# A change to a kernel

A Trainium2 kernel in Tile. Each change is traced through the code before it is run; then its result is given, and at the end why.

## The kernel

This version passes the check below. Parts that the changes do not touch are left out, as marked.

~~~python
from collections import deque
from contextlib import ExitStack, nullcontext
import concourse.bass as bass
import concourse.tile as tile
from concourse import mybir
from concourse.masks import make_identity
from concourse._compat import with_exitstack
F32 = mybir.dt.float32
F32R = mybir.dt.float32r
BF16 = mybir.dt.bfloat16
I32 = mybir.dt.int32
F8W = mybir.dt.float8e5
AF = mybir.ActivationFunctionType
OP = mybir.AluOpType
AX = mybir.AxisListType
P = 128
H = 8
HD = 16
G = 2
J = 4
SLOT = 32
EPS = 1e-5
MASKED = -1e30
FLOOR = -1e29
NEG_SLOPE = 0.2
SOON = 120
LANES = 4
FIRST = 1
AT = {"xP": (4, 6), "proj": (5, 7, 9, 11, 17, 19), "post": (13, 15, 17, 18, 21, 22, 22, 23, 24, 25, 27, 29, 31, 35, 38, 40)}
AT_V_LAST = (9, 11, 17, 19, 20, 21)
AT_FIRST = (12, 14, 16, 18, 20, 22)
T_AT = 22
STACK_AT = 24
AT_END = {3: (12, 21, 22, 24, 25, 26, 27, 28, 30, 31), 2: (8, 9, 13, 14, 15, 16, 17, 18, 20, 21)}
AHEAD = 4
BOTH_ON_DVE = (3, 7, 8, 15, 23, 24, 26, 28, 30, 31)
TILES = {"w": 8, "x": LANES + 1, "last": 2}
BLOCKED = -57344.0
LOW_BITS = 507307272.0
HIGH_BITS = 1621981420.0
LAYER = ["Wq", "Wk", "Wv", "Wo", "bo", "ln1_g", "ln1_b", "W1", "b1", "W2", "b2", "ln2_g", "ln2_b"]
LAST = ["W", "a_src", "a_dst", "ln_gamma", "ln_beta"]
def rows_of(v, n=P):
    return bass.AP(tensor=v.tensor, offset=v.offset, ap=[[0, n], [1, v.shape[0]]])
def gnn_stack(tc: tile.TileContext, a: dict, out: bass.AP):
    nc = tc.nc
    with tc.tile_pool(name="flag", bufs=1) as fp:
        flag = fp.tile([1, 1], I32, name="flag")
        fast_path(tc, a, out, flag)
        bad = nc.values_load(flag[0:1, 0:1], min_val=0, max_val=1024)
        with tc.If(bad > 0):
            general_path(tc, a, out)
def load_layer(nc, queue, pool, a, l, names, raw=None):
    w = {}
    for n in names:
        src = a[f"L{l}_gnn_{n}"]
        if n in ("Wq", "Wk"):
            t = pool.tile([P, src.shape[1]], F32, name=f"{n}{l}")
            if raw is not None:
                queue.dma_start(raw[n], src)
                nc.vector.tensor_copy(t.rearrange("p (g j d) -> p j g d", g=G, j=J),
                                      raw[n].rearrange("p (j g d) -> p j g d", g=G, j=J))
            for g in range(G if raw is None else 0):
                queue.dma_start(t.rearrange("p (g j d) -> p g j d", g=G, j=J)[:, g],
                                src.rearrange("i (j g d) -> i g j d", g=G, j=J)[:, g])
        elif n == "b1":
            t = pool.tile([P, src.shape[0] // P], F32, name=f"{n}{l}")
            queue.dma_start(t, src.rearrange("(f p) -> p f", p=P))
        elif n == "W2":
            t = pool.tile([P, src.shape[0] // P, src.shape[1]], F32, name=f"{n}{l}")
            queue.dma_start(t, src.rearrange("(f p) d -> p f d", p=P))
        elif len(src.shape) == 2:
            t = pool.tile([P, src.shape[1]], F32, name=f"{n}{l}")
            queue.dma_start(t, src)
        else:
            t = pool.tile([P, src.shape[0]], F32, name=f"{n}{l}")
            queue.dma_start(t, rows_of(src))
        w[n] = t
    return w
def layer_norm(nc, work, half_neg, r, gain, bias):
    _, NT, D = r.shape
    st = work.tile([P, NT, 6], F32, tag="st", name="st", bufs=2)
    mv = work.tile([P, NT, 2], F32, tag="mv", name="mv", bufs=2)
    rs = work.tile([P, NT], F32, tag="rs", name="rs", bufs=2)
    for t in range(NT):
        nc.vector.bn_stats(st[:, t, :], r[:, t, :])
    for t in range(NT):
        nc.vector.bn_aggr(mv[:, t, :], st[:, t, :])
    nc.vector.tensor_scalar(rs, mv[:, :, 1], EPS, None, op0=OP.add)
    nc.gpsimd.tensor_tensor(rs, rs, half_neg, OP.pow)
    for t in range(NT):
        nc.vector.tensor_scalar(r[:, t, :], r[:, t, :], mv[:, t, 0:1], rs[:, t:t + 1],
                                op0=OP.subtract, op1=OP.mult)
    nc.gpsimd.tensor_mul(r, r, gain[:, None, :].to_broadcast([P, NT, D]))
    nc.gpsimd.tensor_add(r, r, bias[:, None, :].to_broadcast([P, NT, D]))
@with_exitstack
def fast_path(ctx: ExitStack, tc: tile.TileContext, a: dict, out: bass.AP, flag):
    nc = tc.nc
    x_dram, adj = a["x"], a["adj"]
    B, N, D = x_dram.shape
    NT = N // P
    NH = N // 512
    L = 3
    FF = a["L0_gnn_W1"].shape[1]
    NF = FF // P
    const = ctx.enter_context(tc.tile_pool(name="const", bufs=1))
    work = ctx.enter_context(tc.tile_pool(name="work", bufs=1))
    psum = ctx.enter_context(tc.tile_pool(name="psum", bufs=1, space=bass.MemoryType.PSUM))
    dram = ctx.enter_context(tc.tile_pool(name="dram", bufs=1, space=bass.MemoryType.DRAM))
    def slot(dtype=F32):
        return psum.tile([P, N], dtype, tag="s", name="s", bufs=3)
    def bank():
        if head[0] or tail[0]:
            return slot()[:, :512]
        return psum.tile([P, 512], F32, tag="t", name="t", bufs=1)
    head, tail = [True], [False]
    def half_tile(name):
        return work.tile([P, 512], F32, tag="w", name=name, bufs=TILES["w"])
    def e_tile():
        return work.tile([P, J, 512], F32, tag="e", name="e", bufs=5)
    def edge_tile(dtype=F32):
        return work.tile([P, N], dtype, tag="ee", name="ee", bufs=2)
    def tokens(v):
        return v.rearrange("(h j t e) d -> j e h t d", h=2, j=4, t=4)
    def load_x(b):
        t = work.tile([P, NT, D], F32, tag="x", name="x", bufs=TILES["x"])
        for j in range(4):
            queue = nc.scalar if b == 0 and j % 2 else nc.sync
            for h in range(2):
                queue.dma_start(t[j * SLOT:(j + 1) * SLOT, 4 * h:4 * h + 4], tokens(x_dram[b])[j][:, h])
        return t
    assert B % LANES == 0 and NT == 8 and D == H * HD == P and N == 2 * 512
    state = {("x", 0): load_x(0)}
    raw = {n: work.tile([P, D], F32, tag="row", name=n, bufs=2) for n in ("Wk", "Wq")}
    W = [load_layer(nc, nc.sync, const, a, 0, ("Wk", "Wq"), raw)]
    W[0].update(load_layer(nc, nc.scalar, const, a, 0, ("Wv", "bo")))
    def fetch(b):
        def run():
            state["x", b] = load_x(b)
        return run
    identf = const.tile([P, P], F32)
    make_identity(nc, identf)
    identb = const.tile([P, P], BF16)
    nc.vector.tensor_copy(identb, identf)
    half_neg = const.tile([P, NT], F32)
    nc.gpsimd.memset(half_neg, -0.5)
    ones = const.tile([P, 1], F32)
    nc.gpsimd.memset(ones, 1.0)
    blocked = const.tile([P, 1], F32)
    nc.gpsimd.memset(blocked, BLOCKED)
    chk = const.tile([P, 2, B * (L + 1)], F32)
    mask01 = const.tile([P, NT, N], F8W)
    mask_add = const.tile([P, NT, N], F8W)
    rows_in = []
    for t in range(NT):
        if t < 5:
            ai = work.tile([P, 2, N], I32, tag="e", name="ai", bufs=5)
# ... lines 158 to 160 left out
        else:
            ai = work.tile([P, N], I32, tag="Wk", name="ai", bufs=4)
            ab = work.tile([P, N], BF16, tag="Wq", name="ab", bufs=4)
        rows_in.append((ai, ab))
    def load_rows(ts):
        for t in ts:
            nc.sync.dma_start(rows_in[t][0], adj[t * P:(t + 1) * P, :])
    def neighbours(t):
        ai, ab = rows_in[t]
        nc.vector.tensor_scalar(ab, ai, 0.0, None, op0=OP.not_equal)
    def mask_rows(t):
        ab = rows_in[t][1]
        ps = slot(BF16)
        for k in range(NT):
            nc.tensor.transpose(ps[:, k * P:(k + 1) * P], ab[:, k * P:(k + 1) * P], identb)
        return ps
    def masks(t, ps):
        psv = ps.rearrange("p (k q) -> p k q", q=P)
        nc.vector.tensor_copy(mask01[:, :, t * P:(t + 1) * P], psv, saturate=False)
        nc.scalar.activation(mask_add[:, :, t * P:(t + 1) * P], psv, AF.Identity, scale=-BLOCKED, bias=blocked,
                             saturate=False)
    def norm_weights(queue, l):
        for n in ("ln1_g", "ln1_b", "ln2_g", "ln2_b"):
            t = const.tile([P, 1], F32, name=f"{n}c{l}")
            queue.dma_start(t, a[f"L{l}_gnn_{n}"].rearrange("(p o) -> p o", o=1))
            W[l][n + "c"] = t
    def add_bias(queue, n, l, m, k):
        t = work.tile([P, D], F32, tag="row", name="row", bufs=2)
        queue.dma_start(t, rows_of(a[f"L{l}_gnn_{n}"]))
        nc.gpsimd.tensor_add(W[k][m], W[k][m], t)
    def first_weights():
        W[0].update(load_layer(nc, nc.sync, const, a, 0, ("Wo", "b2", "W1", "b1", "W2", "ln1_g", "ln2_g")))
        norm_weights(nc.sync, 0)
    wl = {}
    w_nodes = const.tile([P, D + 2], F32)
    ln2_b_last = const.tile([P, D], F32)
    def other_weights(l):
        if l < L:
            W.append(load_layer(nc, nc.sync, const, a, l, [n for n in LAYER if n not in ("ln1_b", "ln2_b")]))
            norm_weights(nc.sync, l)
            return
        nc.sync.dma_start(ln2_b_last, rows_of(a[f"L{L - 1}_gnn_ln2_b"]))
        for n in LAST:
            src = a[f"L3_gnn_{n}"]
# ... lines 205 to 207 left out
            elif n in ("a_src", "a_dst"):
                t = const.tile([P, 1], F32, name=n)
                nc.sync.dma_start(t, src.rearrange("(p o) -> p o", o=1))
            else:
                t = const.tile([P, D], F32, name=n)
                nc.sync.dma_start(t, rows_of(src))
            wl[n] = t
    def biases(l):
        if l:
            add_bias(nc.sync, "ln2_b", l - 1, "bo", l)
        add_bias(nc.sync, "ln1_b", l, "b2", l)
    def last_weights(a2):
        nc.vector.tensor_copy(a2[:, 0:1], wl["a_src"])
        nc.vector.tensor_copy(a2[:, 1:2], wl["a_dst"])
        ps = bank()
        nc.tensor.transpose(ps[:, :P], w_nodes[:, :D], identf)
        w3t = work.tile([P, P], F32, tag="row", name="w3t", bufs=2)
        nc.vector.tensor_copy(w3t, ps[:, :P])
        return w3t
    def last_columns(a2, w3t):
        ps = bank()
        nc.tensor.matmul(ps[:, :2], w3t, a2, start=True, stop=True)
        nc.vector.tensor_copy(w_nodes[:, D:], ps[:, :2])
    def fold_norms(l):
# ... lines 232 to 238 left out
        if l:
            t = const.tile([P, 3], F32, name=f"bqkv{l}")
# ... lines 241 to 245 left out
        if l:
            w["bvs"] = work.tile([P, P], F32, tag="row", name="bvs", bufs=2)
            nc.vector.tensor_copy(w["bvs"], w["bWv"].to_broadcast([P, P]))
    def fold_bias(l):
        ps = bank()
        nc.tensor.matmul(ps[:, :P], W[l]["bvs"], W[l]["Wo"], start=True, stop=True)
        nc.vector.tensor_add(W[l]["bo"], W[l]["bo"], ps[:, :P])
    def at_last():
        a2 = const.tile([P, 2], F32)
        w3t = []
        return [lambda: w3t.append(last_weights(a2)), lambda: last_columns(a2, w3t.pop())]
# ... lines 257 to 262 left out
    for i in range(2):
        t = const.tile([P, NT, H, HD + 1], F32, name=f"v{i}")
        nc.gpsimd.memset(t, 1.0)
        v_bufs.append(t)
    def soon():
        return nullcontext() if head[0] else tc.high_priority(offset=SOON)
    def xt_tile(name):
        return work.tile([P, 2, 512], F32, tag="xt", name=name, bufs=2)
    def transpose_half(dst, src, h, gain=None, bias=None):
        ps = bank()
        for t in range(4):
            nc.tensor.transpose(ps[:, t * P:(t + 1) * P], src[:, 4 * h + t, :], identf)
        dv, pv = dst.rearrange("p (j t e) -> p t j e", j=4, t=4), ps.rearrange("p (t j e) -> p t j e", j=4, t=4)
        with soon():
            if gain is None:
                nc.scalar.copy(dv, pv)
            else:
                nc.scalar.activation(dv, pv, AF.Identity, scale=gain, bias=bias)
    def send_half(src, h):
        xb = work.tile([P, 4, P], F32, tag="xb", name="xb", bufs=2)
        with tc.issue_after(behind["dve"]):
            nc.vector.transpose(xb.rearrange("p k (t e) -> p t k e", e=SLOT),
                                src[:, 4 * h:4 * h + 4, :].rearrange("p t (k e) -> p t k e", e=SLOT))
        d = dram.tile([P, 4, P], F32, tag="tr", name="tr", bufs=4)
        for j in range(4):
            nc.sync.dma_start(d.rearrange("(k e) j c -> e k j c", k=4)[:, :, j], xb[j * SLOT:(j + 1) * SLOT])
        return d
    def moved(dst, src):
        s = {}
        def send(h):
            def run():
                s[h] = send_half(src(), h)
            return run
        def get(h):
            def run():
                nc.sync.dma_start(dst()[:, h], s[h].rearrange("p j c -> p (j c)"))
            return run
        return [(2, send(0), "*"), (1, get(0), "*"), (3, send(1), "*"), (1, get(1), "*")]
    def by_columns(dst, lhsT, rhs, start=True, stop=True):
        for j in range(0, P, SLOT):
            cols = lhsT[:, j // SLOT, :] if len(lhsT.shape) == 3 else lhsT[:, j:j + SLOT]
            nc.tensor.matmul(dst[j:j + SLOT, :], cols, rhs, start=start, stop=stop)
    def by_slots(v):
        return v.rearrange("p (j t e) -> p t j e", j=4, t=4)
    def v3(ps):
        return ps.rearrange("p (t d) -> p t d", d=D)
    def rows(v, n=NT):
        return v[:, None, :].to_broadcast([P, n, D])
    def project(lhs, rhs, h, out, slots=True):
        ps = bank()
        for t in range(4):
            for f in range(len(lhs)):
                by_columns(ps[:, t * P:(t + 1) * P],
                           by_slots(lhs[f])[:, t] if slots else lhs[f][:, t * P:(t + 1) * P], rhs[f],
                           start=(f == 0), stop=(f == len(lhs) - 1))
        out(slice(4 * h, 4 * h + 4), ps)
    def with_stats(x):
        return (x, work.tile([P, NT, 6], F32, tag="st", name="st", bufs=4),
                work.tile([P, NT, 2], F32, tag="mv", name="mv", bufs=4))
    def stats(n, ts):
        z, st, mv = n
        for t in range(ts.start, ts.stop):
            nc.vector.bn_stats(st[:, t, :], z[:, t, :])
        for t in range(ts.start, ts.stop):
            nc.vector.bn_aggr(mv[:, t, :], st[:, t, :])
    def add_and_stats(n):
        def out(ts, ps):
            with soon():
                nc.vector.tensor_add(n[0][:, ts, :], v3(ps), n[0][:, ts, :])
            stats(n, ts)
        return out
    def normalise(n, ts):
        scalars(n, ts)
        subtract_scale(n, ts)
    def scalars(n, ts):
        mv = n[2]
        m, v = mv[:, ts, 0], mv[:, ts, 1]
        nc.gpsimd.tensor_scalar(m, m, -1.0, None, op0=OP.mult)
        nc.gpsimd.tensor_scalar(v, v, EPS, None, op0=OP.add)
        nc.gpsimd.tensor_tensor(v, v, half_neg[:, ts], OP.pow)
    def subtract_scale(n, ts):
        z, _, mv = n
        for t in range(ts.start, ts.stop):
            nc.gpsimd.tensor_scalar(z[:, t, :], z[:, t, :], mv[:, t, 0:1], mv[:, t, 1:2], op0=OP.add, op1=OP.mult)
    def scale_shift(z, gain, bias):
        n = z.shape[1]
        nc.gpsimd.tensor_mul(z, z, rows(gain, n))
        nc.gpsimd.tensor_add(z, z, rows(bias, n))
    checks = [0]
    def check_range(r):
        for k, op in enumerate((OP.min, OP.max)):
            nc.vector.tensor_reduce(chk[:, k, checks[0]:checks[0] + 1].bitcast(I32), r.bitcast(I32), AX.X, op)
        checks[0] += 1
    def proj_tasks(m, v_last=False):
        b, l = blocks[m]
        w = W[l]
        def split(n, h):
            def run():
                if h == 0:
                    state[n, m] = [work.tile([P, N], F32R, tag="hl", name=i, bufs=4) for i in ("hi", "lo")]
                hi, lo = state[n, m]
                c = slice(h * 512, (h + 1) * 512)
                ps = bank()
                need_if(("xT", m))
                need_if(("xP", m))
                by_columns(ps, w[n], state["xT", m][:, h])
                with soon():
                    if l == 0:
                        nc.scalar.copy(hi[:, c], ps)
                        low[now[0]] = nc.vector.tensor_sub(lo[:, c], ps, hi[:, c].bitcast(F32)).ins
                    else:
                        b = w["b" + n]
                        nc.scalar.activation(hi[:, c], ps, AF.Identity, scale=1.0, bias=b)
                        low[now[0]] = nc.vector.scalar_tensor_tensor(lo[:, c], ps, b, hi[:, c].bitcast(F32), op0=OP.add,
                                                                     op1=OP.subtract).ins
            return run
        def v(h):
            def out(ts, ps):
                with soon():
                    nc.scalar.copy(v_bufs[m % 2][:, ts].rearrange("p t h s -> p (t h) s")[:, :, :HD],
                                   ps.rearrange("p (m d) -> p m d", d=HD))
            def run():
                need_if(("xT", m))
                need_if(("xP", m))
                project([state["xT", m][:, h]], [w["Wv"]], h, out, slots=False)
            return run
        pieces = [split("Wk", 0), split("Wk", 1), split("Wq", 0), split("Wq", 1)]
        pieces = pieces + [v(0), v(1)] if v_last else [v(0), v(1)] + pieces
        return [(2, f, "") for f in pieces]
    def transpose_x(m, by_dma=True):
        b, l = blocks[m]
        x, xT = state["x", b], xt_tile("xT")
        state["xT", m] = xT
        if by_dma:
            put(moved(lambda: xT, lambda: x), ("xT", m))
        elif m == 0:
            for h in range(2):
                transpose_half(xT[:, h], x, h)
        else:
            put([(0, lambda: transpose_half(xT[:, 0], x, 0), ""), (0, lambda: transpose_half(xT[:, 1], x, 1), "")],
                ("xP", m), first=True)
        def scale():
            with tc.issue_after(behind["pool"]) if m else nullcontext():
                nc.gpsimd.tensor_mul(x, x, rows(W[l - 1]["ln2_g"]))
        def shift():
            with tc.issue_after(behind["pool"]) if m else nullcontext():
                nc.gpsimd.tensor_add(x, x, rows(W[l]["bo"]))
        if m:
            put(([(6, scale, "*")] if l else []) + [(2 if l else 6, shift, "*")], ("shifted", m))
        else:
            shift()
    behind, low = {}, {}
    def stack(m, g):
        for pp in range(2):
            for n, order in (("Wk", (0, 1, 0, 1)), ("Wq", (0, 0, 1, 1))):
                t = work.tile([P, N], F32R, tag=n, name=n, bufs=4)
                r0 = (g * J + 2 * pp) * HD
                for i, part in enumerate(order):
                    behind["stack"] = nc.sync.dma_start(t[i:P:4, :].bitcast(F32), state[n, m][part][r0:r0 + 2 * HD, :].bitcast(F32)).ins
                state[n, g, pp] = t
    def score_step(step):
# ... lines 424 to 426 left out
        for pp in range(2):
            q, k = state["Wq", g, pp], state["Wk", g, pp]
            ps = slot()
            for r in range(2):
                nc.tensor.matmul(ps[:, r * 512:(r + 1) * 512], k[64 * r:64 * r + 64, kt * P:(kt + 1) * P],
                                 q[64 * r:64 * r + 64, q0:q0 + 512], start=True, stop=True)
            ev = e[:, 2 * pp:2 * pp + 2, :]
            psv = ps.rearrange("p (r q) -> p r q", q=512)
            both = now[0] % (4 * NT) in BOTH_ON_DVE
            on_pool = pp == 0 and not both
            m = (mask01 if on_pool else mask_add)[:, kt, q0:q0 + 512][:, None, :].to_broadcast([P, 2, 512])
            if on_pool:
                nc.scalar.activation(ev, psv, AF.Exp, scale=HD ** -0.5)
                behind["pool"] = nc.gpsimd.tensor_mul(ev, ev, m).ins
            else:
                with tc.issue_after(low[now[0] - 2]) if now[0] - 2 in low and not head[0] else nullcontext():
                    behind["dve"] = nc.vector.tensor_add(ev, psv, m).ins
                masked.append((2 * step_no[0] + pp + (not both), ev))
        step_no[0] += 1
        exponentials()
        return e
    masked, step_no = [], [0]
    def exponentials(n=None):
        while masked and (n is not None or masked[0][0] < 2 * step_no[0] - 1):
            _, ev = masked.pop(0)
            nc.scalar.activation(ev, ev, AF.Exp, scale=HD ** -0.5)
    def av_step(step, e, acc, first, last):
        m, g, qh, kt = step
        for j in range(J):
            nc.tensor.matmul(acc[j * SLOT:j * SLOT + HD + 1, :], v_bufs[m % 2][:, kt, 2 * j + g, :], e[:, j, :],
                             start=first, stop=last)
    def finish(g, qh, acc):
        def run():
            if g == 0 and qh == 0:
                state["A"] = work.tile([P, 2, 16, G, HD], F32, tag="A", name="A", bufs=1)
                state["recs"] = work.tile([P, G, 2, 16], F32, tag="recs", name="recs", bufs=2)
            tt = work.tile([P, 16, SLOT], F32, tag="tt", name="tt", bufs=1)
            with soon(), tc.issue_after(behind["dve"]) if not tail[0] else nullcontext():
                nc.vector.transpose(tt.rearrange("p a b -> p (a b)"), acc)
            rec = state["recs"][:, g, qh, :]
            with soon():
                nc.vector.reciprocal(rec, tt[:, :, HD])
                nc.gpsimd.tensor_mul(state["A"][:, qh, :, g, :], tt[:, :, :HD],
                                     rec[:, :, None].to_broadcast([P, 16, HD]))
        return run
    def post_tasks(m, quick=False):
        b, l = blocks[m]
        w = W[l]
        s = {}
        att, recs = state["A"], state["recs"]
        def gather(h):
            def run():
                s["aT", h] = half_tile("aT")
                nc.vector.transpose(s["aT", h], att[:, h].rearrange("p k g d -> p (k g d)"))
                if h == 1:
                    check_range(recs.rearrange("p g h k -> p (g h k)"))
            return run
        def out_proj(h):
            def run():
                if h == 0:
                    need_if(("shifted", m))
                    s["n1"] = with_stats(state["x", b])
                project([s["aT", h]], [w["Wo"]], h, add_and_stats(s["n1"]))
                normalise(s["n1"], slice(4 * h, 4 * h + 4))
            return run
        def x1t(h, alone=False):
            def run():
                x1 = s["n1"][0]
                if h == 0:
                    s["x1T"] = xt_tile("x1T")
                transpose_half(s["x1T"][:, h], x1, h)
                if alone:
                    scale_shift(x1[:, 4 * h:4 * h + 4, :], w["ln1_g"], w["b2"])
                elif h == 1:
                    scale_shift(x1, w["ln1_g"], w["b2"])
            return run
        def x1_by(op, v):
            def run():
                with tc.issue_after(behind["pool"]):
                    op(s["n1"][0], s["n1"][0], rows(w[v]))
            return run
        def normed(ts):
            def run():
                with tc.issue_after(behind["pool"]):
                    if ts.start == 0:
                        scalars(s["n2"], slice(0, NT))
                    subtract_scale(s["n2"], ts)
            return run
        def ffn1(f, h):
            def run():
                s["h", f, h] = half_tile("hT")
                ps = bank()
                by_columns(ps, w["W1"][:, f * P:(f + 1) * P], s["x1T"][:, h])
                with soon():
                    nc.scalar.activation(s["h", f, h], ps, AF.Relu, bias=w["b1"][:, f:f + 1], scale=1.0)
            return run
        def ffn2(h, alone=False):
            def run():
                if h == 0:
                    s["n2"] = with_stats(state["x", b])
                project([s["h", f, h] for f in range(NF)], [w["W2"][:, f, :] for f in range(NF)], h,
                        add_and_stats(s["n2"]))
                if alone:
                    normalise(s["n2"], slice(4 * h, 4 * h + 4))
            return run
        def both():
            with tc.issue_after(behind["dve"]):
                gather(0)()
                gather(1)()
        def x1():
            return s["n1"][0]
        def x1T():
            if "x1T" not in s:
                s["x1T"] = xt_tile("x1T")
            return s["x1T"]
        together = [(6, both, "+w +w *"), (1, out_proj(0), "-w"), (1, out_proj(1), "-w")]
        if quick:
            together += [(5, x1t(0), ""), (1, x1t(1), "")]
            together += [(1, ffn1(f, h), "+w") for h in range(2) for f in range(2)]
            together += [(1, ffn2(0, True), "-w -w"), (1, ffn2(1, True), "-w -w")]
        else:
            together += moved(x1T, x1)
            together += [(0, x1_by(nc.gpsimd.tensor_mul, "ln1_g"), "*"), (1, ffn1(0, 0), "+w"),
                         (0, x1_by(nc.gpsimd.tensor_add, "b2"), "*"), (1, ffn1(1, 0), "+w"), (2, ffn1(0, 1), "+w"),
                         (1, ffn1(1, 1), "+w"), (1, ffn2(0), "-w -w"), (1, ffn2(1), "-w -w"),
                         (3, normed(slice(0, 4)), "*"), (2, normed(slice(4, NT)), "*")]
        alone = [[(1, gather(h), "+w"), (1, out_proj(h), "-w"), (3, x1t(h, True), ""), (1, ffn1(0, h), "+w"),
                  (1, ffn1(1, h), "+w"), (1, ffn2(h, True), "-w -w")] for h in range(2)]
        return together, alone
    g_rows = const.tile([P, N], F32R)
    h_rows = const.tile([P, 512], F32R)
    def last_tasks(b):
        s = {}
        g0 = 32 * (b % 2)
        def xt(h):
            def run():
                w = W[L - 1]
                if h == 0:
                    s["col"] = work.tile([P, 4, NT], F32, tag="col", name="col", bufs=2)
                    s["hd"] = [work.tile([P, 4, D + 1], F32, tag="w", name="hd", bufs=TILES["w"]) for _ in range(2)]
                    s["n"] = with_stats(state["x", b])
                s["xT", h] = half_tile("xT")
                transpose_half(s["xT", h], state["x", b], h, w["ln2_gc"], w["ln2_bc"])
            return run
        def nodes(t0, t1):
            def run():
                col, ts = s["col"], slice(t0, t1)
                halves = [slice(max(t0, 4 * h), min(t1, 4 * h + 4)) for h in range(2)]
                halves = [(c, s["hd"][c.start // 4][:, c.start % 4:(c.stop - 1) % 4 + 1, :])
                          for c in halves if c.start < c.stop]
                ps = bank()
                for t in range(t0, t1):
                    by_columns(ps[:, (t - t0) * (D + 2):(t - t0 + 1) * (D + 2)],
                               s["xT", t // 4][:, t % 4 * P:(t % 4 + 1) * P], w_nodes)
                pv = ps[:, :(t1 - t0) * (D + 2)].rearrange("p (t d) -> p t d", d=D + 2)
                with soon():
                    nc.scalar.activation(col[:, 2, ts], pv[:, :, D + 1], AF.Exp, scale=NEG_SLOPE)
                    nc.scalar.activation(col[:, 0:2, ts].rearrange("p c t -> p t c"), pv[:, :, D:], AF.Exp,
                                         scale=1 - NEG_SLOPE)
                    for c, hd in halves:
                        nc.vector.tensor_mul(hd[:, :, :D], pv[:, c.start - t0:c.stop - t0, :D],
                                             col[:, 2, c, None].to_broadcast([P, c.stop - c.start, D]))
                for c, hd in halves:
                    nc.scalar.copy(hd[:, :, D], col[:, 2, c])
            return run
        def rows_gh():
            ps = bank()[:2 * NT, :P]
            nc.tensor.transpose(ps, s["col"][:, 0:2, :].rearrange("p c t -> p (c t)"), identf)
            parts = work.tile([2 * NT, 2, P], F32R, tag="parts", name="parts", bufs=1)
            with soon():
                nc.scalar.copy(parts[:, 0, :], ps)
                nc.vector.tensor_sub(parts[:, 1, :], ps, parts[:, 0, :].bitcast(F32))
            s["parts"] = parts
        def send_rows():
            parts = s["parts"]
            for r in range(2):
                queue = nc.scalar if r and b == B - 1 else nc.sync
                for i in range(4):
                    row = 64 * r + g0 + i
                    queue.dma_start(g_rows[row:row + 1, :].bitcast(F32), parts[:NT, i // 2, :].bitcast(F32))
                    queue.dma_start(h_rows[row:row + 1, :].bitcast(F32),
                                    parts[NT + 4 * r:NT + 4 * r + 4, i % 2, :].bitcast(F32))
        def edges(v):
            def run():
                e = s["e", v] = edge_tile().rearrange("p (k q) -> p k q", q=P)
                half, t = slice(v // 4 * 512, v // 4 * 512 + 512), v % 4 * SLOT
                ps = slot()
                for k in range(4):
                    for r in range(2):
                        row = slice(64 * r + g0, 64 * r + g0 + 4)
                        nc.tensor.matmul(ps[:, r * 512 + k * P:r * 512 + (k + 1) * P], h_rows[row, k * P:(k + 1) * P],
                                         g_rows[row, half].rearrange("p (j q) -> p j q", j=4)[:, :, t:t + SLOT],
                                         start=True, stop=True)
                for j in range(4):
                    q = v // 4 * 512 + j * P + t
                    nc.vector.scalar_tensor_tensor(e[:, :, j * SLOT:(j + 1) * SLOT],
                                                   ps.rearrange("p (k q) -> p k q", q=P)[:, :, j * SLOT:(j + 1) * SLOT],
                                                   1.0, mask01[:, :, q:q + SLOT], op0=OP.max, op1=OP.mult)
            return run
        def aggregate(v):
            def run():
                e, ps = s["e", v], bank()
                for t in range(NT):
                    by_columns(ps[:, :D + 1], e[:, t, :], s["hd"][t // 4][:, t % 4, :], start=(t == 0), stop=(t == NT - 1))
                nc.vector.reciprocal(s["col"][:, 3, v:v + 1], ps[:, D:D + 1])
                nc.vector.scalar_tensor_tensor(s["n"][0][:, v, :], ps[:, :D], s["col"][:, 3, v:v + 1],
                                               state["x", b][:, v, :], op0=OP.mult, op1=OP.add)
                stats(s["n"], slice(v, v + 1))
                if v % 4 == 3:
                    with tc.issue_after(behind["pool"]):
                        normalise(s["n"], slice(v - 3, v + 1))
                if v == NT - 1:
                    check_range(s["col"].rearrange("p c t -> p (c t)"))
            return run
        def by_rows(op, z, v, n=NT):
            def run():
                with tc.issue_after(behind["pool"]):
                    op(z(), z(), rows(v(), n))
            return run
        def x():
            return state["x", b]
        def y(h):
            return lambda: s["n"][0][:, 4 * h:4 * h + 4, :]
        def store(h):
            def run():
                y = s["n"][0]
                queue = nc.scalar if h and b == B - 1 else nc.sync
                for j in range(4):
                    queue.dma_start(tokens(out[b])[j][:, h], y[j * SLOT:(j + 1) * SLOT, 4 * h:4 * h + 4, :])
            return run
        def two(f, g):
            def run():
                f()
                g()
            return run
        mul, add = nc.gpsimd.tensor_mul, nc.gpsimd.tensor_add
        tasks = [(5, xt(0), "+w +last +w +w"), (1, xt(1), "+w"), (2, nodes(0, 3), ""), (2, nodes(3, 6), ""),
                 (0, by_rows(mul, x, lambda: W[L - 1]["ln2_g"]), "*"), (2, nodes(6, 8), "-w -w"),
                 (0, by_rows(add, x, lambda: ln2_b_last), "*"), (2, rows_gh, ""), (1, send_rows, "*"), (7, edges(0), "")]
        for v in range(NT - 1):
            tasks.append((2, two(edges(v + 1), aggregate(v)), ""))
            if v in (4, 6):
                tasks.append((0, by_rows((mul, add)[v // 2 - 2], y(0), lambda v=v: wl[("ln_gamma", "ln_beta")[v // 2 - 2]], 4), "*"))
        tasks += [(2, aggregate(NT - 1), ""), (2, store(0), "-last -w -w *"), (1, by_rows(mul, y(1), lambda: wl["ln_gamma"], 4), "*"),
                  (2, by_rows(add, y(1), lambda: wl["ln_beta"], 4), "*"), (3, store(1), "-x *")]
        return tasks
    blocks = [(b, l) for p in range(0, B, LANES) for l in range(L) for b in range(p, p + LANES)]
    chains = []
    done = {("fetch", b) for b in range(2)}
    now = [0]
    free = dict(TILES)
    free["x"] -= 2
    def put(tasks, mark, chain=None, first=False, table=None):
        if chain is None:
            chain = {"due": now[0], "queue": deque()}
            chains.insert(0 if first else len(chains), chain)
        for n, task in enumerate(tasks):
            at = now[0] // (4 * NT) * 4 * NT + (table or AT[mark[0]])[n] if mark[0] in AT else None
            chain["queue"].append(task + (mark if n == len(tasks) - 1 else None, at))
        return chain
    def take(chain):
        _, f, tiles, mark, _ = chain["queue"][0]
        if any(free[t[1:]] == 0 for t in tiles.split() if t[0] == "+"):
            return False
        chain["queue"].popleft()
        f()
        for t in tiles.replace("*", "").split():
            free[t[1:]] += -1 if t[0] == "+" else 1
        done.add(mark)
        chain["due"] = now[0]
        if not chain["queue"]:
            chains.remove(chain)
        return True
    def is_due(chain):
        gap, at = chain["queue"][0][0], chain["queue"][0][4]
        return now[0] >= max(chain["due"] + gap, at or 0)
    def piece():
        used = False
        for chain in sorted(chains, key=lambda c: c["queue"][0][4] is None):
            while chain["queue"] and is_due(chain):
                alone = "*" not in chain["queue"][0][2]
                if used and alone or not take(chain):
                    break
                used = used or alone
    def need(mark):
        while mark not in done:
            first = next(c for c in chains if any(q[3] == mark for q in c["queue"]))
            assert take(first) or any(take(c) for c in list(chains) if c is not first)
    def need_if(mark):
        if any(q[3] == mark for c in chains for q in c["queue"]):
            need(mark)
    with tc.manual_schedule(engines={mybir.EngineType.PE, mybir.EngineType.Activation, mybir.EngineType.DVE,
                                     mybir.EngineType.SP}):
        load_rows(range(4))
        transpose_x(0, by_dma=False)
        put(proj_tasks(0), ("proj", 0))
        need(("proj", 0))
        low.clear()
        stack(0, 0)
# ... lines 726 to 728 left out
        for t in range(5):
# ... lines 730 to 732 left out
            if 0 < t < 5:
                masks(t - 1, ps[t - 1])
    head[0] = False
    sums = psum.tile([P, 512], F32, tag="acc", name="acc", bufs=1)
    nc.vector.memset(sums, 0.0)
    waiting = deque()
# ... lines 739 to 741 left out
    def av_due(n):
        for item in [w for w in waiting if w[2] <= n]:
            step, e, _ = item
            half = step[:3]
            if half not in accs:
                if accs:
                    continue
# ... lines 749 to 756 left out
            b, l = blocks[m]
            while g == 0 and qh == 0 and last_attn:
                need(last_attn.pop())
            finish(g, qh, accs.pop(half))()
            if m == len(blocks) - 1:
                if g == G - 1:
                    if qh == 0:
                        final.append(post_tasks(m)[1])
                    put(final[0][qh], ("final", qh), first=True)
                    if qh == 1:
                        put(last_tasks(b), ("last", b), chains[0])
            elif g == G - 1 and qh == 1:
                post = post_tasks(m, len(blocks) - m in AT_END)[0]
                chain = put(post[:1], ("attn", b, l))
                put(post[1:], ("post", b, l), chain, table=AT_END.get(len(blocks) - m))
                last_attn.append(("attn", b, l))
                if l == L - 1:
                    put(last_tasks(b), ("last", b), chain)
    def source(m):
        b, l = blocks[m]
        return ("post", b, l - 1) if l else ("fetch", b)
    n = 0
    with tc.manual_schedule(engines={mybir.EngineType.PE, mybir.EngineType.Activation, mybir.EngineType.SP}):
        for m, (b, l) in enumerate(blocks):
            order = [(g, qh) for g in range(G) for qh in range(2)]
            if m in (0, len(blocks) - 1):
                order.sort(key=lambda x: x[1])
            for at, (g, qh, kt) in enumerate((g, qh, kt) for g, qh in order for kt in range(NT)):
                now[0] = n
                if at == (6 if m == 0 else 1):
                    stack(m, 1)
                if at == 0 and m + 2 < len(blocks) and blocks[m + 2][1] == 0:
                    put([(0, fetch(blocks[m + 2][0]), "+x")], ("fetch", blocks[m + 2][0]))
                if m + 1 < len(blocks):
                    if at == (9 if m == 0 else 0) and ("xT", m + 1) not in state:
                        need(source(m + 1))
                        transpose_x(m + 1, by_dma=False)
                    if at == T_AT and m + 2 < len(blocks) and source(m + 2) in done:
                        transpose_x(m + 2)
                    if at == (6 if m == 0 else 0):
                        late = any(c["queue"][-1][3] == ("xP", m + 1) for c in chains)
                        put(proj_tasks(m + 1, late), ("proj", m + 1), first=True,
                            table=AT_FIRST if m == 0 else AT_V_LAST if late else None)
                    if at == (24 if m == 0 else STACK_AT):
                        need(("proj", m + 1))
                        stack(m + 1, 0)
                step = m, g, qh, kt
                if FIRST <= n < FIRST + 4:
                    with tc.manual_schedule(engines={mybir.EngineType.DVE}):
                        e = score_step(step)
                        neighbours(4 + n - FIRST)
                        masks(4 + n - FIRST, mask_rows(4 + n - FIRST))
                else:
                    e = score_step(step)
                waiting.append((step, e, n + AHEAD))
                av_due(n)
                piece()
                for run in setup.get(n, ()):
                    run()
                n += 1
        exponentials(0)
        for n in range(n, n + 2 * AHEAD):
            now[0] = n
            av_due(n)
            piece()
        tail[0] = True
        while chains:
            now[0] += 1
            for chain in list(chains):
                if is_due(chain):
                    take(chain)
    ext = const.tile([P, 2], F32)
    ei = ext.bitcast(I32)
    nc.vector.tensor_reduce(ei[:, 0:1], chk[:, 0, :].bitcast(I32), AX.X, OP.min)
    nc.vector.tensor_reduce(ei[:, 1:2], chk[:, 1, :].bitcast(I32), AX.X, OP.max)
    bad = const.tile([P, 2], F32)
    nc.vector.tensor_scalar(bad[:, 0:1], ei[:, 0:1], LOW_BITS, None, op0=OP.is_lt)
    nc.vector.tensor_scalar(bad[:, 1:2], ei[:, 1:2], HIGH_BITS, None, op0=OP.is_gt)
    ps = bank()
    nc.tensor.matmul(ps[:1, :2], ones, bad, start=True, stop=True)
    both = const.tile([1, 2], F32)
    nc.vector.tensor_copy(both, ps[:1, :2])
    nc.vector.tensor_add(flag, both[:, 0:1], both[:, 1:2])
@with_exitstack
def general_path(ctx: ExitStack, tc: tile.TileContext, a: dict, out: bass.AP):
    nc = tc.nc
    x_dram, adj = a["x"], a["adj"]
    B, N, D = x_dram.shape
    NT = N // P
    NH = N // 512
    L = 3
    NF = a["L0_gnn_W1"].shape[1] // P
    const = ctx.enter_context(tc.tile_pool(name="gconst", bufs=1))
    work = ctx.enter_context(tc.tile_pool(name="gwork", bufs=1))
    psum = ctx.enter_context(tc.tile_pool(name="gpsum", bufs=1, space=bass.MemoryType.PSUM))
    def slot():
        return psum.tile([P, N], F32, tag="s", name="s", bufs=3)
    def w4(name="w4"):
        return work.tile([P, N], F32, tag="w4", name=name, bufs=6)
    identf = const.tile([P, P], F32)
    make_identity(nc, identf)
    half_neg = const.tile([P, NT], F32)
    nc.gpsimd.memset(half_neg, -0.5)
    W = [load_layer(nc, nc.scalar, const, a, l, [n for n in LAYER if n not in ("Wq", "Wk")]) for l in range(L)]
    for l in range(L):
        for n in ("Wq", "Wk"):
            t = const.tile([P, H, SLOT], F32, name=f"{n}{l}")
            nc.gpsimd.memset(t, 0.0)
            nc.sync.dma_start(t[:, :, :HD], a[f"L{l}_gnn_{n}"].rearrange("i (h d) -> i h d", d=HD))
            W[l][n] = t
    wl = {}
    for n in LAST:
        src = a[f"L3_gnn_{n}"]
        if n == "W":
            t = const.tile([P, D], F32, name="W3")
            nc.scalar.dma_start(t, src)
        elif n in ("a_src", "a_dst"):
            t = const.tile([P, 1], F32, name=n)
            nc.scalar.dma_start(t, src.rearrange("(p o) -> p o", o=1))
        else:
            t = const.tile([P, D], F32, name=n)
            nc.scalar.dma_start(t, rows_of(src))
        wl[n] = t
    a_dst_all = const.tile([P, P], F32)
    nc.vector.tensor_copy(a_dst_all, wl["a_dst"].to_broadcast([P, P]))
    mask = const.tile([P, NT, N], BF16)
    for t in range(NT):
        ai = work.tile([P, N], I32, tag="w4", name="ai", bufs=6)
        nc.sync.dma_start(ai, adj[t * P:(t + 1) * P, :])
        nc.vector.tensor_scalar(mask[:, t, :], ai, 0.0, MASKED, op0=OP.is_equal, op1=OP.mult)
    def transposed(src, name):
        ps = slot()
        for t in range(NT):
            nc.tensor.transpose(ps[:, t * P:(t + 1) * P], src[:, t, :], identf)
        dst = w4(name)
        nc.scalar.copy(dst, ps)
        return dst
    def v3(ps):
        return ps.rearrange("p (t d) -> p t d", d=D)
    def add_row(r, v):
        nc.gpsimd.tensor_add(r, r, v[:, None, :].to_broadcast([P, NT, D]))
    def exp_tile(src, t, scale):
        e = work.tile([P, N], F32, tag="e", name="e", bufs=3)
        mx = work.tile([P, 3], F32, tag="mx", name="mx", bufs=4)
        nc.vector.tensor_tensor_reduce(e, src, mask[:, t, :], 1.0, FLOOR, OP.add, OP.max, mx[:, 0:1])
        nc.vector.tensor_scalar(mx[:, 1:2], mx[:, 0:1], -scale, None, op0=OP.mult)
        nc.scalar.activation(e, e, AF.Exp, bias=mx[:, 1:2], scale=scale, accum_out=mx[:, 2:3])
        ps = slot()
        for c in range(NT):
            nc.tensor.transpose(ps[:, c * P:(c + 1) * P], e[:, c * P:(c + 1) * P], identf)
        eT = work.tile([P, N], F32, tag="eT", name="eT", bufs=2)
        nc.scalar.copy(eT, ps)
        return eT, mx[:, 2:3]
    def layer(l, x):
# ... lines 911 to 913 left out
        for n in ("Wq", "Wk"):
            for g in range(2):
# ... lines 916 to 919 left out
                t = work.tile([P, N], F32, tag="qk", name="qk", bufs=4)
# ... lines 921 to 926 left out
        v = work.tile([P, NT, D], F32, tag="v", name="v", bufs=1)
        nc.scalar.copy(v, v3(ps))
        add_row(x, w["bo"])
        attn = work.tile([P, NT, D], F32, tag="attn", name="attn", bufs=1)
        for t in range(NT):
            for h in range(H):
# ... lines 933 to 939 left out
                acc = psum.tile([P, 512], F32, tag="acc", name="acc", bufs=2)
# ... lines 941 to 943 left out
                rec = work.tile([P, 1], F32, tag="rec", name="rec", bufs=2)
# ... lines 945 to 951 left out
        x1 = work.tile([P, NT, D], F32, tag="x1", name="x1", bufs=1)
# ... lines 953 to 972 left out
    def last(x):
# ... lines 974 to 976 left out
            nc.tensor.matmul(ps[:, h * 512:(h + 1) * 512], wl["W"], xT[:, h * 512:(h + 1) * 512],
                             start=True, stop=True)
# ... lines 979 to 982 left out
            nc.tensor.matmul(ps[:, t * P:(t + 1) * P], xT[:, t * P:(t + 1) * P], wl["W"],
                             start=True, stop=True)
        hh = work.tile([P, NT, D], F32, tag="v", name="h", bufs=1)
# ... lines 986 to 989 left out
        si = work.tile([P, 2, NT], F32, tag="si", name="si", bufs=1)
# ... lines 991 to 998 left out
        y = work.tile([P, NT, D], F32, tag="x1", name="y", bufs=1)
        for t in range(NT):
# ... lines 1001 to 1004 left out
            acc = psum.tile([P, 512], F32, tag="acc", name="acc", bufs=2)
# ... lines 1006 to 1008 left out
            rec = work.tile([P, 1], F32, tag="rec", name="rec", bufs=2)
# ... lines 1010 to 1014 left out
    with tc.For_i(0, B, 1) as b:
        x = work.tile([P, NT, D], F32, tag="x", name="x", bufs=1)
# ... lines 1017 to 1021 left out
_INS = ["x", "adj"] + [f"L{l}_gnn_{n}" for l in range(3) for n in LAYER] + [f"L3_gnn_{n}" for n in LAST]
def kernel(**inputs):
# ... lines 1024 to 1030 left out
    for name in _INS:
        v = _np.ascontiguousarray(inputs[name])
        arrays[f"in_{name}_dram"] = v
        args[name] = nc.dram_tensor(f"in_{name}_dram", v.shape, _mybir.dt.from_np(v.dtype),
                                    kind="ExternalInput").ap()
    shape = inputs["x"].shape
    out = nc.dram_tensor("out_0_dram", shape, _mybir.dt.float32, kind="ExternalOutput").ap()
# ... lines 1038 to 1042 left out
~~~

## The check

Each version is built for the chip and then run in the instruction-level simulator with its race detector on. The run must end, and the outputs must be finite and agree with the reference within bounds. A version can fail by a data race, a semaphore race, a deadlock, NaN or inf, wrong values, a read of memory that it has not written, or a refusal by the build. The simulator fills memory that was never written with NaN and refuses most reads of bytes that still belong to an earlier tile. Tile gives a tile its slot at its first write; tiles of one tag take their slots in the order in which the code first writes them, while other ready work may be reordered; a deadlock over slots is found when the kernel is built.

## Change 1, to the kernel above

~~~diff
--- before.py
+++ after.py
@@ -26,13 +26,14 @@
 SOON = 120
 LANES = 4
 FIRST = 1
-AT = {"xP": (4, 6), "proj": (5, 7, 9, 11, 17, 19), "post": (13, 15, 17, 18, 21, 22, 22, 23, 24, 25, 27, 29, 31, 35, 38, 40)}
+AT = {"xP": (7, 8), "proj": (5, 7, 9, 11, 17, 19), "post": (13, 15, 17, 18, 21, 22, 22, 23, 24, 25, 27, 29, 31, 35, 38, 40)}
 AT_V_LAST = (9, 11, 17, 19, 20, 21)
 AT_FIRST = (12, 14, 16, 18, 20, 22)
 T_AT = 22
 STACK_AT = 24
 AT_END = {3: (12, 21, 22, 24, 25, 26, 27, 28, 30, 31), 2: (8, 9, 13, 14, 15, 16, 17, 18, 20, 21)}
 AHEAD = 4
+POOL_FREE = (0, 1, 2, 3, 4, 5, 6, 19, 20, 21, 22, 23, 29, 30, 31)
 BOTH_ON_DVE = (3, 7, 8, 15, 23, 24, 26, 28, 30, 31)
 TILES = {"w": 8, "x": LANES + 1, "last": 2}
 BLOCKED = -57344.0
@@ -567,6 +568,9 @@
                     s["n"] = with_stats(state["x", b])
                 s["xT", h] = half_tile("xT")
                 transpose_half(s["xT", h], state["x", b], h, w["ln2_gc"], w["ln2_bc"])
+                if h == 1:
+                    put([(1, by_rows(mul, x, lambda: W[L - 1]["ln2_g"]), "*~"),
+                         (2, by_rows(add, x, lambda: ln2_b_last), "*~")], ("scaled", b), first=True)
             return run
         def nodes(t0, t1):
             def run():
@@ -623,8 +627,15 @@
                                                    ps.rearrange("p (k q) -> p k q", q=P)[:, :, j * SLOT:(j + 1) * SLOT],
                                                    1.0, mask01[:, :, q:q + SLOT], op0=OP.max, op1=OP.mult)
             return run
+        mul, add = nc.gpsimd.tensor_mul, nc.gpsimd.tensor_add
+        def norm(h):
+            def run():
+                with tc.issue_after(behind["pool"]):
+                    normalise(s["n"], slice(4 * h, 4 * h + 4))
+            return run
         def aggregate(v):
             def run():
+                need_if(("scaled", b))
                 e, ps = s["e", v], bank()
                 for t in range(NT):
                     by_columns(ps[:, :D + 1], e[:, t, :], s["hd"][t // 4][:, t % 4, :], start=(t == 0), stop=(t == NT - 1))
@@ -633,8 +644,9 @@
                                                state["x", b][:, v, :], op0=OP.mult, op1=OP.add)
                 stats(s["n"], slice(v, v + 1))
                 if v % 4 == 3:
-                    with tc.issue_after(behind["pool"]):
-                        normalise(s["n"], slice(v - 3, v + 1))
+                    put([(1, norm(v // 4), "*~"), (2, by_rows(mul, y(v // 4), lambda: wl["ln_gamma"], 4), "*~"),
+                         (1, by_rows(add, y(v // 4), lambda: wl["ln_beta"], 4), "*~"),
+                         (2, store(v // 4), "-x -last *" if v == NT - 1 else "*")], ("out", b, v // 4), first=True)
                 if v == NT - 1:
                     check_range(s["col"].rearrange("p c t -> p (c t)"))
             return run
@@ -659,21 +671,16 @@
                 f()
                 g()
             return run
-        mul, add = nc.gpsimd.tensor_mul, nc.gpsimd.tensor_add
         tasks = [(5, xt(0), "+w +last +w +w"), (1, xt(1), "+w"), (2, nodes(0, 3), ""), (2, nodes(3, 6), ""),
-                 (0, by_rows(mul, x, lambda: W[L - 1]["ln2_g"]), "*"), (2, nodes(6, 8), "-w -w"),
-                 (0, by_rows(add, x, lambda: ln2_b_last), "*"), (2, rows_gh, ""), (1, send_rows, "*"), (7, edges(0), "")]
+                 (2, nodes(6, 8), "-w -w"), (2, rows_gh, ""), (1, send_rows, "*"), (7, edges(0), "")]
         for v in range(NT - 1):
             tasks.append((2, two(edges(v + 1), aggregate(v)), ""))
-            if v in (4, 6):
-                tasks.append((0, by_rows((mul, add)[v // 2 - 2], y(0), lambda v=v: wl[("ln_gamma", "ln_beta")[v // 2 - 2]], 4), "*"))
-        tasks += [(2, aggregate(NT - 1), ""), (2, store(0), "-last -w -w *"), (1, by_rows(mul, y(1), lambda: wl["ln_gamma"], 4), "*"),
-                  (2, by_rows(add, y(1), lambda: wl["ln_beta"], 4), "*"), (3, store(1), "-x *")]
+        tasks.append((2, aggregate(NT - 1), "-w -w"))
         return tasks
     blocks = [(b, l) for p in range(0, B, LANES) for l in range(L) for b in range(p, p + LANES)]
     chains = []
     done = {("fetch", b) for b in range(2)}
-    now = [0]
+    now, pool_at = [0], [0]
     free = dict(TILES)
     free["x"] -= 2
     def put(tasks, mark, chain=None, first=False, table=None):
@@ -690,7 +697,9 @@
             return False
         chain["queue"].popleft()
         f()
-        for t in tiles.replace("*", "").split():
+        if "~" in tiles:
+            pool_at[0] = now[0]
+        for t in tiles.replace("*", "").replace("~", "").split():
             free[t[1:]] += -1 if t[0] == "+" else 1
         done.add(mark)
         chain["due"] = now[0]
@@ -698,7 +707,9 @@
             chains.remove(chain)
         return True
     def is_due(chain):
-        gap, at = chain["queue"][0][0], chain["queue"][0][4]
+        gap, tiles, at = chain["queue"][0][0], chain["queue"][0][2], chain["queue"][0][4]
+        if "~" in tiles and not tail[0] and (now[0] % (4 * NT) not in POOL_FREE or now[0] < pool_at[0] + 2):
+            return False
         return now[0] >= max(chain["due"] + gap, at or 0)
     def piece():
         used = False
~~~

### Trace

1. Hunks, in diff order.
- `AT["xP"]` changes from (4, 6) to (7, 8), moving the two on-chip transposes of a late x. `POOL_FREE` is new: 15 of the 32 step offsets.
- `xt(1)` now puts a two-task chain ("scaled", b), holding the ln2_g multiply and the ln2_b add on x. `norm(h)` is new.
- `aggregate` gains `need_if(("scaled", b))`. At v = 3 and v = 7 it puts a chain ("out", b, 0 or 1): norm, multiply, add, store.
- The old inline scale, gamma, beta and store tasks leave the `tasks` list.
- `pool_at` is new; `take` strips "~" and records the step. `is_due` holds "~" tasks to `POOL_FREE` and two steps apart until the tail.
- Tag touched: "x" (5 slots), with the token counts `x`, `last` and `w`. No PSUM shape and no hand-written semaphore changes.

2. The xP move. These tasks only set when `transpose_half` runs. `split` and `v` both call `need_if(("xT", m))` and `need_if(("xP", m))` before reading `state["xT", m]`, so an earlier projection forces the transposes first. For the late case the table is `AT_V_LAST`, starting at 9, after 7 and 8. The order is kept.

3. The scaled chain. Could x be scaled before `transpose_half` reads it? The put follows both transposes in program order, and Tile orders the later write after the read. Could `aggregate` add an unscaled x? `need_if(("scaled", b))` precedes the `scalar_tensor_tensor` that reads `state["x", b][:, v, :]`. Those two tasks have no "+" token, so `take` cannot refuse them.

4. Names and mutation. `mul, add` are now bound before the closures that use them are called, and `y` and `store` are closures called later, so no name is unbound. Putting into `chains` during a task is safe in `piece`, which iterates a sorted copy. In the tail loop a "scaled" chain sits ahead of the chain that can force it, so `is_due` does not meet its emptied queue there.

5. Token counts. `-w -w` stays on the final aggregate. `-x -last` now sits on the store of ("out", b, 1). Does that store still come after everything that uses this x? `with_stats(state["x", b])` returns x itself, so `s["n"][0]` is the x tile and `store(0)` and `store(1)` read the same slot. Formerly one chain issued store(0) before store(1). Now halves 0 and 1 are separate chains, both put with `first=True`, so the later one (half 1) stands in front.

6. Timing for b = 0, layer 2, m = 8. This assumes B of at least 8; B is not printed, though the code loops over groups of `LANES` and gives x `LANES + 1` buffers. The post chain is put around block 9, offset 3. Its last task has table value 40, which is block 10 offset 8. `xt(0)` is due five later, at 13, but the timed out_proj holds that step, so it runs at 14. `xt(1)` runs at 16. The nodes tasks run at 18, 20 and 22, `rows_gh` at 24, `send_rows` at 25, and `edges(0)` at +7, which is block 11 offset 0. The pairs follow at 2, 4, 6, 8 and on: aggregate(3) at 8, aggregate(7) at 16.

7. Chain out-0 is put at offset 8; its norm is due at 9, but 7 to 18 are not in `POOL_FREE`. Chain out-1 is put in front at 16. At 19 out-1 stands first and takes its norm; `pool_at` blocks out-0 until 21. The b = 1 last chain, displaced to about 18 and 20, puts its scaled chain in front; that takes 21 and 23. Offsets 24 to 28 hold 24 to 28 closed. At 29 out-1 takes multiply, at 31 add. Out-0 has run nothing by the end of block 11. Without the b = 1 chain, out-1 would take 19, 21 and 23 and store at 25, still ahead of out-0. The reversal therefore does not hang on a one-step slip.

8. Tokens at that moment: `free["x"]` starts at 3. Fetches of b = 2, 3 and 4 take it to 0. Fetch 5 is put in block 11 and cannot be taken. At block 12 offset 0, `("xT", 13)` is not in `state`, because fetch 5 was not done at `T_AT`, so `need(source(13))` asks for ("fetch", 5).

9. `need` calls `take(first)`, which fails on x = 0, then takes from the other chains in list order. The front chain is out-1, whose remaining task is store(1) with `-x -last`. `any` stops there. The next trip takes fetch 5, so `load_x(5)` is issued now. Out-0 still owes its norm, multiply, add and store(0).

10. Does that load have a slot? The "x" tag has 5 slots, held by b = 0 to 4. Tiles 1 to 4 are still in use, and tile 0 has later accesses, ending in store(0). The new tile's first write must wait until tile 0 is released, after store(0). Both are on SP: `load_x` uses `nc.sync` for b other than 0, and `store(0)` chooses `nc.sync` because h is 0. The surrounding `manual_schedule` names `EngineType.SP`, so code order is kept on that queue. The load stands before store(0) and waits for it; store(0) stands behind the load. That is a cycle, and a deadlock over slots is found at build.

11. Could Tile reorder it? SP is among the fixed engines, and out-0's Pool work does not move the store ahead. Could the race in step 5 instead overwrite x silently? Tile tracks the accessors, so the early token yields a wait, not a data race.

12. Remaining places. `-last` is freed as early, which affects "col", "st" and "mv", but the x cycle already covers the path. The gamma and beta rows are loaded well before. `av_due`, `last_tasks`' weights in `other_weights`, `fold_norms` and `score_step` are partly left out and are not judged.

13. Weighing: the scaled chain is closed by `need_if`. The token release in out-1 ahead of out-0 is not closed by any printed line, and with more than `LANES` batches it should make the x load wait on a store queued behind it. The forecast is a deadlock over x slots; the main doubt is whether the tested B is only 4.

Verdict before the run: it deadlocks (chance of passing: 14 in 100).

### Result

The version deadlocked.

~~~text
DeadlockException: Deadlock detected!
Tile x_10970 (needed by I-10971, InstDMACopy from kernel.py::131) is waiting for a slot of tag 'x' (without tag= or offset=, a tile's tag is its name) of pool 'work' (bufs=5); all of that tag's slots are held by x_1059, x_239, x_311, x_70, x_8705.
If the tiles on a line above must be live at the same time, raise bufs= for their tag or give some of them another tag.
  line 1049, in kernel: with _tile.TileContext(nc) as tc:
~~~

## Trying a fix

Steps 7 to 10 already found this fault. The message fits them: x_10970, written at line 131, waits for a slot of tag 'x' (bufs=5), and the five holders match batches 0 to 4. Batch 0 is still owed `store(0)` when `-x -last` is applied.

~~~diff
--- before.py
+++ after.py
@@ -645,7 +645,9 @@
                 stats(s["n"], slice(v, v + 1))
                 if v % 4 == 3:
-                    put([(1, norm(v // 4), "*~"), (2, by_rows(mul, y(v // 4), lambda: wl["ln_gamma"], 4), "*~"),
+                    half = s.get("out")
+                    s["out"] = put([(1, norm(v // 4), "*~"), (2, by_rows(mul, y(v // 4), lambda: wl["ln_gamma"], 4), "*~"),
                          (1, by_rows(add, y(v // 4), lambda: wl["ln_beta"], 4), "*~"),
-                         (2, store(v // 4), "-x -last *" if v == NT - 1 else "*")], ("out", b, v // 4), first=True)
+                         (2, store(v // 4), "-x -last *" if v == NT - 1 else "*")], ("out", b, v // 4),
+                        half if half and half["queue"] else None, first=True)
                 if v == NT - 1:
                     check_range(s["col"].rearrange("p c t -> p (c t)"))
~~~

Half 1 now queues behind half 0 while that chain has tasks left, so `-x -last` follows both stores and `load_x` follows them on SP. An emptied chain is not reused, since it has left `chains`. The risk is that half 1 runs later and holds its `mv` tile and `last` token longer. Recounted for batch 0, `need` drains the chain at block 12 offset 0, before the next `out_proj`. Left-out lines keep some doubt. Chance of passing: 82 in 100.

The patched version passed the check.

The run confirms that with half 1 queued behind half 0 the load of x gets its slot, and no hidden second fault showed; the patched version was not run on a chip. It cures the fault. It gives up interleaving the halves, more order than the token needs: only its release has to follow `store(0)`. That release could instead go to whichever store comes last, which no run tested.

## Why change 1 failed

Tile gives a tile its slot at its first write, and tiles of one tag take slots in the order in which the code writes them. With SP held to code order, a load on SP that reuses a slot has to stand behind every access of the tile it replaces that is itself on SP or waits for SP work behind the load. Before the change one chain issued `store(0)` ahead of `store(1)`, which carried `-x`, so the token came after both.

On a chip. The build stops while the instructions are being ordered, so no program exists and nothing reaches a chip.

The trace in hindsight. The forecast of a deadlock was right. Steps 5 and 7 to 10 decided it, and recounting the schedule gives the offsets of steps 6 and 7 again.

One detail of step 5 is false: `-w -w` does not stay on the final aggregate but moves there from the old `store(0)` task, which carried `"-last -w -w *"`. The forecast does not rest on it. The remark in step 12 that the gamma and beta rows "are loaded well before" rests in part on left-out setup lines.

The open doubt in step 13, whether B is only 4, is settled: the message lists six x tiles, and B of 4 would need four loads, so B is at least 8, as the assert asks for a multiple of `LANES`. The patched version passed with the rest of the change in place, so the chain order was the only fault that the check found.

To carry over. When one task chain is split in two and a token is released by the last task of one part, check the remaining accesses to the tile in the other part: each one on the queue held to code order that carries the next load, or dependent on work behind that load, must be issued before the load that the release lets through. Check the list order and the gating rules, since an inserted-first chain can overtake the earlier half.
